# A change to a kernel

A Trainium2 kernel in raw Bass. Each change is traced through the code before it is run; then its result is given, and at the end why.

## The inputs

From the reference program:

~~~python
kernel_name = 'mk_prb_d1_jaxref_r8_603534'
_drawn_inputs = setup_inputs
def setup_inputs(seed: int=0):
    np.random.seed(seed)
    _w = jnp.asarray
    def _L0_attn_setup():
        import jax, jax.numpy as jnp
        import numpy as np
        N_HEAD = 16
        MIN_CTX = 32
        FULL_CTX = 128
        def _pruning_ratio(T):
            if T < MIN_CTX:
                return 1.0
            if T >= FULL_CTX:
                return 0.2
            progress = (T - MIN_CTX) / (FULL_CTX - MIN_CTX)
            return 0.5 - 0.3 * progress
        key = jax.random.key(seed)
        ks = jax.random.split(key, 3)
        B, T, C = (2, 256, 128)
        x = jax.random.normal(ks[0], (B, T, C), jnp.float32)
        w_attn = jax.random.normal(ks[1], (3 * C, C), jnp.float32) * 0.02
        b_attn = jnp.zeros((3 * C,), jnp.float32)
        w_proj = jax.random.normal(ks[2], (C, C), jnp.float32) * 0.02
        b_proj = jnp.zeros((C,), jnp.float32)
        return {'x': x, 'w_attn': w_attn, 'b_attn': b_attn, 'w_proj': w_proj, 'b_proj': b_proj}
    _L0_attn_in = _L0_attn_setup()
    def _L0_ffn_setup():
        import jax, jax.numpy as jnp
        import numpy as np
        B, S, D_MODEL, D_FF, E, R, TOP_K = (4, 256, 128, 512, 8, 16, 2)
        key = jax.random.key(seed)
        ks = jax.random.split(key, 9)
        sd = 1.0 / np.sqrt(D_MODEL)
        return {'hidden_states': jax.random.normal(ks[0], (B, S, D_MODEL), jnp.float32), 'wi': jax.random.normal(ks[1], (D_FF, D_MODEL), jnp.float32) * sd, 'bi': jax.random.normal(ks[2], (D_FF,), jnp.float32) * 0.01, 'wo': jax.random.normal(ks[3], (D_MODEL, D_FF), jnp.float32) * (1.0 / np.sqrt(D_FF)), 'bo': jax.random.normal(ks[4], (D_MODEL,), jnp.float32) * 0.01, 'lora_A': jax.random.normal(ks[5], (E, R, D_MODEL), jnp.float32) * sd, 'lora_B': jax.random.normal(ks[6], (E, D_FF, R), jnp.float32) * 0.02, 'gate_w': jax.random.normal(ks[7], (E, D_MODEL), jnp.float32) * sd, 'gate_b': jax.random.normal(ks[8], (E,), jnp.float32) * 0.01}
    _L0_ffn_in = _L0_ffn_setup()
    _d = {'L0_attn_x': _L0_attn_in['x'], 'L0_attn_w_attn': _L0_attn_in['w_attn'], 'L0_attn_b_attn': _L0_attn_in['b_attn'], 'L0_attn_w_proj': _L0_attn_in['w_proj'], 'L0_attn_b_proj': _L0_attn_in['b_proj'], 'L0_ffn_wi': _L0_ffn_in['wi'], 'L0_ffn_bi': _L0_ffn_in['bi'], 'L0_ffn_wo': _L0_ffn_in['wo'], 'L0_ffn_bo': _L0_ffn_in['bo'], 'L0_ffn_lora_A': _L0_ffn_in['lora_A'], 'L0_ffn_lora_B': _L0_ffn_in['lora_B'], 'L0_ffn_gate_w': _L0_ffn_in['gate_w'], 'L0_ffn_gate_b': _L0_ffn_in['gate_b']}
    _x0 = _d['L0_attn_x']
    _d['L0_attn_x'] = jax.random.normal(jax.random.fold_in(jax.random.key(seed), 1), (8, 512, 128), dtype=_x0.dtype)
    del _x0
    return _d
def setup_inputs(seed=0):
    import zlib
    import numpy as np
    out = dict(_drawn_inputs(seed))
    spreads = {'L0_attn_b_attn': (0.0, 0.531), 'L0_attn_b_proj': (0.0, 0.1)}
    factors = {'L0_attn_w_attn': 8.0,
     'L0_attn_w_proj': 3.586,
     'L0_ffn_bi': 8.0,
     'L0_ffn_bo': 6.371,
     'L0_ffn_gate_b': 23.412}
    for name, (base, spread) in spreads.items():
        noise = np.random.default_rng([zlib.crc32(name.encode()), seed]).standard_normal(out[name].shape)
        drawn = base * np.exp(spread * noise) if base else spread * noise
        out[name] = jnp.asarray(drawn.astype(out[name].dtype))
    for name, factor in factors.items():
        out[name] = (out[name] * factor).astype(out[name].dtype)
    return out
~~~

## The kernel

This version passes the check below. Parts that the changes do not touch are left out, as marked.

~~~python
from contextlib import ExitStack
import concourse.bass as bass
from concourse import mybir
F32 = mybir.dt.float32
BF16 = mybir.dt.bfloat16
ALU = mybir.AluOpType
ACT = mybir.ActivationFunctionType
AX = mybir.AxisListType.X
P = 128
B, T, C = 8, 512, 128
XN = 3
NH, HD = 16, 8
NA = T // P
HALF = ((0, 1), (2, 3))
FF, NE, R = 512, 8, 16
NF = FF // P
KEEP = max(1, int(T * 0.2)) - 1
SCALE = 1.0 / HD ** 0.5
EPS = 1e-5
BIG = 1.0e30
MARK = -3.0e38
FAST = 2
SLACK = 8 * FAST
ROUNDS_IN = 3
REACH = 0.36
PART = 0.6
AIM = KEEP - SLACK / 2 + 0.5
PADS = SLACK
ROUNDS = -(-KEEP // 8)
WIDE = PADS + T
VW = HD + 1
OW = 32
HALF_OW = OW // 2
PAIR = 41
OUT_COLS = HALF_OW * NH
Q_PART = (0, 0, 1, 1, 0, 2)
K_PART = (0, 1, 0, 1, 2, 0)
ROWS = 96
UNITS = [(a, h, 4 // w) for a, w in ((0, 1), (1, 2), (2, 4), (3, 4)) for h in range(0, NH, 4 // w)]
NU = len(UNITS)
LAST = [max(u for u in range(NU) if UNITS[u][0] == a) for a in range(NA)]
HEADS_TO = [sum(x[2] for x in UNITS[:u + 1]) for u in range(NU)]
OFF = [P * a * (a + 1) // 2 for a in range(NA + 1)]
FOFF = [sum(T - P * x for x in range(c)) for c in range(NA + 1)]
NS_RING, NT_RING, NM_RING = 3, 2, 2
NBANKS = NM_RING + NT_RING + NS_RING + 1
NA_RING, NP_RING = 7, 6
LAG_T, LAG_P = 4, 5
OUT_LAG = 0
TAIL = 13
QUAD = 4
GROUPS = NH // QUAD
GROUP_OF = [GROUPS * a + h // QUAD for a, h, g in UNITS]
ORDER = [8 * (i // 8) + 2 * (i % 4) + i % 8 // 4 for i in range(NH)]
ENDS_GROUP = [u + 1 == NU or GROUP_OF[u + 1] != GROUP_OF[u] for u in range(NU)]
PLACE_OF = {(a, h + j): (u, (a + 1) * j) for u, (a, h, g) in enumerate(UNITS) for j in range(g)}
NG = NA * GROUPS
def ffn_jobs(z, masks, hidden, downs):
    return [("z", z, "act"), ("mask0", masks[0], "dve"), ("mask1", masks[1], "dve")] + \
        [(f"h{f}{j}", hidden[f] + j, "act") for f in range(NF) for j in range(2)] + \
        [("down0", downs[0], "dve"), ("down1", downs[1], "dve")]
FIRST_FFN = ffn_jobs(6, (17, 19), (22, 24, 27, 30), (34, 36))
FFN_JOBS = ffn_jobs(4, (8, 8), (15, 18, 21, 23), (29, 31))
OT_AT, YT_AT, PROJ_AT = (19, 50), (22, 52), (40, 55)
ATT_JOBS = [(f"ot{a}", OT_AT[a], "dve") for a in range(2)] + [(f"yt{a}", YT_AT[a], "act") for a in range(2)] + \
    [("proj0", PROJ_AT[0], "dve"), ("proj1", PROJ_AT[1], "dve")]
AHEAD = 26
FIRST_AT = {
# ... lines 69 to 77 left out
SECOND_AT = {
# ... lines 79 to 81 left out
PREP_AT = {
# ... lines 83 to 91 left out
PREP_JOBS = [("xt", "act"), ("q", "act"), ("k", "act"), ("v0", "act"), ("v1", "act")] + \
    [(f"s{c}", "act") for c in range(NA)] + [(f"f{a}", "dve") for a in range(NA)] + [("flag", "dve")]
NW, NW_SMALL = 6, 7
HEAD_JOBS = [("q0", 0, 3 - AHEAD), ("k0", 0, 3 - AHEAD), ("q0", 1, 23 - AHEAD), ("k0", 1, 23 - AHEAD)]
WEIGHT_JOBS = [("w_attn", 0), ("small", 9), ("rows", 9), ("w_in", 20), ("w_out", 20), ("lora_b", 20)]
BIAS_AT = -13
# ... lines 98 to 105 left out
        self.at, self.number, self.bank, self.before, self.reads = {}, {}, {}, {}, {}
        self.last = {}
# ... lines 108 to 131 left out
    def slot(self, name, m):
        if m == 0:
            return FIRST_AT[name] - AHEAD
        if m == 1 and name in SECOND_AT:
            return SECOND_AT[name]
        return PREP_AT[name] + NU * (m - 1)
def build(nc, x, w_attn, b_attn, w_proj, b_proj, wi, bi, wo, bo, lora_a, lora_b, gate_w, gate_b, out):
    ctx = ExitStack()
    with ctx:
        def sb(name, shape, dt=F32):
            return ctx.enter_context(nc.sbuf_tensor(name, shape, dt))
        def sem(name):
            return ctx.enter_context(nc.semaphore(name))
        ident = sb("ident", [P, P])
        ident16 = sb("ident16", [P, P], BF16)
        ones = sb("ones", [P, T])
        causal = sb("causal", [P, P])
        minus_half = sb("minus_half", [P, NA])
        half_mark = sb("half_mark", [P, 1])
        not_first = sb("not_first", [P, 2])
        rank = sb("rank", [P, NA, NE])
        ar = sb("ar", [P, NA_RING, T])
        raw = ar[:, :, :].rearrange("p n t -> p (n t)")
        raw_attn = raw[:, 0:384].rearrange("p (t c) -> p t c", t=3)
        raw_wi = raw[:, 384:896].rearrange("p (f c) -> p f c", f=NF)
# ... lines 157 to 182 left out
        xs = sb("xs", [P, XN, NA, C])
        stats = sb("stats", [P, NA, 6])
        mv = sb("mv", [P, NA, 2])
        minus_mean = sb("minus_mean", [P, NA])
        shift = sb("shift", [P, NA])
        var = sb("var", [P, NA])
        rstd = sb("rstd", [P, NA])
        xn = sb("xn", [P, NA, C])
        xnt = sb("xnt", [C, 2, T])
        qk32 = sb("qk32", [P, 2, T])
        parts = sb("parts", [P, 2, 3, T], BF16)
        qs = sb("qs", [ROWS, 2, NH, T], BF16)
        ks = sb("ks", [ROWS, 2, NH, T], BF16)
        first_heads = sb("first_heads", [ROWS, 2, T], BF16)
        va = sb("va", [P, 2, NA, NH // 2 * PAIR + VW])
        ft = sb("ft", [P, FOFF[NA]])
        nf = sb("nf", [P, OFF[NA]])
        work = sb("work", [P, NA, WIDE])
        s0_place = ((0, 0), (1, 0), (2, 0), (1, 3 * P))
        def s0(j, lo, hi):
            row, at = s0_place[j]
            return work[:, row, at + lo:at + hi]
        greatest = sb("greatest", [P, NA])
        damp = sb("damp", [P, NA])
        cut = sb("cut", [P, NA])
        above = sb("above", [P, NA])
        step_to = sb("step_to", [P, NA])
        count = sb("count", [P, NA])
# ... lines 211 to 229 left out
        hot = sb("hot", [P, 2, NA, NE])
        best = sb("best", [P, 3, NA])
        den = sb("den", [P, NA])
        vsum = sb("vsum", [P, 2, NA])
        hot_x = sb("hot_x", [P, 2, 2, NA, NE * R], BF16)
        z = sb("z", [P, T])
        zm = sb("zm", [P, 2, T])
        rest = zm
        h = sb("h", [P, 4, T])
        hsum = sb("hsum", [P, NF, T])
        bias_part = hsum[0:1, 0:3, :].rearrange("o f t -> o (f t)").bitcast(BF16)[:, 0:12 * C]\
            .rearrange("o (j q a c) -> o j q a c", j=2, q=3, a=2)
        down = sb("down", [P, NA, C])
        mx = sb("mx", [P, NA_RING, 4])
        pr = sb("pr", [P, NP_RING, T])
        rec = sb("rec", [P, 2 * NH])
        out_t = sb("out_t", [P, T])
        y = sb("y", [P, NA, NH, HD])
        yt = sb("yt", [P, NA, P])
        res = sb("res", [P, NA, C])
        head0 = [tile[0:HD, :, :].rearrange("d a c -> d (a c)") for tile in (res, down)]
        def bank(name):
            return ctx.enter_context(nc.psum_tensor(name, [P, 512], F32))
        ps_s = [bank(f"ps_s{i}") for i in range(NS_RING)]
        ps_t = [bank(f"ps_t{i}") for i in range(NT_RING)]
        ps_o = bank("ps_o")
# ... lines 256 to 271 left out
        h_sum, stored = s["h_sum"], s["stored"]
        dve_chain, pool_chain, act_chain, sel = s["dve_chain"], s["pool_chain"], s["act_chain"], s["sel"]
        zeroed, cut_set, counted, rested, parted = s["zeroed"], s["cut_set"], s["counted"], s["rested"], s["parted"]
        zeroed_1, w_first, w_rows, w_small = s["zeroed_1"], s["w_first"], s["w_rows"], s["w_small"]
        b_ready = s["b_ready"]
        again, limited, ruled, centred = s["again"], s["limited"], s["ruled"], s["centred"]
        x_d = x.rearrange("b (a p) c -> b p a c", p=P)
        out_d = out.rearrange("b (a p) c -> b p a c", p=P)
        def run_block():
            plan = Plan()
            def into(m):
                return m % 2
            at = plan.slot
            end = NU * B + TAIL
            def full(name, k):
                return plan.number[name, k] + 1
            def wait_full(eng, name, k):
                eng.wait_ge(m_full, full(name, k))
            def wait_read(eng, name, k):
                who, n = plan.reads[name, k]
                eng.wait_ge(act_read if who == "act" else dve_read, n)
            def groups_to(u):
                return NG * (u // NU) + GROUP_OF[u % NU] + 1
            def m_bank(name, k):
                return banks[plan.bank[name, k]]
            with nc.Block() as block:
                def store(sp, k, part):
                    wait_read(sp, ("proj0", "proj1")[part], k)
                    lo, hi = ((0, 2), (2, NA))[part]
                    sp.dma_start(out_d[bass.ds(k, 1), :, lo:hi, :].rearrange("o p a c -> p (o a) c"),
                                 res[:, lo:hi, :]).then_inc(stored, 16)
                @block.sync
                def _(sp):
                    def fetch(m):
                        if m >= 1:
                            sp.wait_ge(x_in, 16 * m)
                        if m >= XN:
                            wait_read(sp, "down1", m - XN)
                        sp.dma_start(xs[:, m % XN, :, :],
                                     x_d[bass.ds(m, 1)].rearrange("o p a c -> p (o a) c")).then_inc(x_in, 16)
                    def make_stacks(m):
                        if m >= 2:
                            sp.wait_ge(scored, NU * (m - 1))
                        else:
                            sp.wait_ge((zeroed, zeroed_1)[m], 2)
                        for lo, hi, done in ((0, 2 * P, halved), (2 * P, T, stacked)) if m == 0 else ((0, T, stacked),):
                            for t in range(2):
                                sp.wait_ge(split, 2 * m + t + 1)
                                stack, part = ((qs, Q_PART), (ks, K_PART))[t]
                                for j in range(len(part)):
                                    sp.dma_start(stack[8 * j:8 * j + 8, into(m), :, lo:hi],
                                                 parts[:, t, part[j], lo:hi]).then_inc(done, 16)
                    def make_first_heads(m):
                        wait_full(sp, "s3", m - 1)
                        sp.wait_ge(split, 2 * m + 2)
                        for j in range(len(Q_PART)):
                            lo, hi = Q_PART[j], 3 + K_PART[j]
                            sp.dma_start(first_heads[8 * j:8 * j + 8, :, :],
                                         parts[0:P:NH, :, :, :].rearrange("p t j c -> p (t j) c")[:, lo:hi + 1:hi - lo, :])\
                                .then_inc(topped, 16)
# ... lines 332 to 350 left out
                    for j in range(2):
                        sp.dma_start(bias_rows[0:3, j, :, :], bias_part[:, j, :, :, :]).then_inc(w_rows, 16)
                    make_stacks(1)
                    for k in range(B):
# ... lines 355 to 369 left out
                def _(pool):
                    chain = [0]
                    def link(ins):
                        chain[0] += 1
                        ins.then_inc(pool_chain, 1)
                        pool.wait_ge(pool_chain, chain[0])
                    link(nc.gpsimd.memset(ident[:, :], 0.0))
                    nc.gpsimd.affine_select(out=ident[:, :], in_=ident[:, :], compare_op=ALU.not_equal, fill=1.0,
                                            base=0, pattern=[[-1, P]], channel_multiplier=1).then_inc(const, 1)
                    link(nc.gpsimd.memset(minus_half[:, :], -0.5))
                    link(nc.gpsimd.memset(not_first[:, :], 1.0))
# ... lines 381 to 385 left out
                                                 fill=1.0, base=0, pattern=[[-1, P]], channel_multiplier=1))
                    link(nc.gpsimd.memset(causal[:, :], 0.0))
                    link(nc.gpsimd.affine_select(out=causal[:, :], in_=causal[:, :], compare_op=ALU.is_ge,
                                                 fill=-BIG, base=0, pattern=[[-1, P]], channel_multiplier=1))
                    link(nc.gpsimd.iota(query[:, :], pattern=[[P, NA]], base=1, channel_multiplier=1,
                                        allow_small_or_imprecise_dtypes=True))
                    link(nc.gpsimd.iota(pad_no[:, :, :], pattern=[[0, NA], [1, PADS]], base=KEEP - SLACK, channel_multiplier=0,
                                        allow_small_or_imprecise_dtypes=True))
                    link(nc.gpsimd.memset(first_heads[:, :, :].rearrange("p t c -> p (t c)").bitcast(F32), 0.0))
                    link(nc.gpsimd.memset(va[:, :, :, :], 1.0))
                    for p in range(NH // 2):
                        link(nc.gpsimd.memset(va[:, :, :, PAIR * p + HALF_OW:PAIR * p + HALF_OW + VW], 0.0))
                    nc.gpsimd.memset(half_mark[:, :], -MARK / 2).then_inc(const, 1)
                    def pool_prepares(n, t):
                        if n == 1 and t == at("root", 0):
                            for stack in (qs, ks):
                                nc.gpsimd.memset(stack[:, 1].rearrange("p h t -> p (h t)").bitcast(F32), 0.0)\
                                    .then_inc(zeroed_1, 1)
                        if t == at("root", n):
                            pool.wait_ge(varred, NA * (n + 1))
                            if n == 0:
                                pool.wait_ge(pool_chain, chain[0])
                            else:
                                pool.wait_ge(xn_done, NA * n)
                                pool.wait_ge(centred, n)
                            nc.gpsimd.tensor_scalar(minus_mean[:, :], mv[:, :, 0], -1.0, None, ALU.mult)\
                                .then_inc(pool_chain, 1)
                            link(nc.gpsimd.tensor_scalar(var[:, :], mv[:, :, 1], EPS, None, ALU.add))
                            chain[0] += 1
                            pool.wait_ge(pool_chain, chain[0])
                            nc.gpsimd.tensor_tensor(rstd[:, :], var[:, :], minus_half[:, :], ALU.pow).then_inc(rooted, 1)
                            pool.wait_ge(rooted, n + 1)
                            nc.gpsimd.tensor_tensor(shift[:, :], minus_mean[:, :], rstd[:, :], ALU.mult).then_inc(centred, 1)
                        for j in range(2):
                            if t == at(("rest_q", "rest_k")[j], n):
                                wait_read(pool, ("q", "k")[j], n)
                                if n >= 2:
                                    wait_full(pool, f"h{NF - 1}1", n - 2)
                                nc.gpsimd.tensor_tensor(rest[:, j, :], qk32[:, j, :], parts[:, j, 0, :], ALU.subtract)\
                                    .then_inc(rested, 1)
                            if t == at(("third_q", "third_k")[j], n):
                                pool.wait_ge(parted, 2 * n + j + 1)
                                nc.gpsimd.tensor_tensor(parts[:, j, 2, :], rest[:, j, :], parts[:, j, 1, :],
                                                        ALU.subtract).then_inc(split, 1)
                        for a in range(NA):
                            if t == at(f"s{a}", n):
                                wait_read(pool, f"s{a}", n)
                                edge = s0(a, 0, P)
                                nc.gpsimd.affine_select(out=edge, in_=edge, compare_op=ALU.is_gt, fill=0.0, base=0,
                                                        pattern=[[1, P]], channel_multiplier=-1).then_inc(ruled, 1)
                            if t == at(f"f{a}", n):
                                wait_read(pool, f"f{a}", n)
                                edge = nf[:, OFF[a] + P * a:OFF[a + 1]]
                                nc.gpsimd.tensor_tensor(edge, edge, causal[:, :], ALU.add).then_inc(nf_done, 1)
                            if t != at(f"mask_{a}", n):
                                continue
                            pool.wait_ge(limited, NA * n + a + 1)
                            edge = work[:, a, PADS + P * a:PADS + P * a + P]
                            link(nc.gpsimd.affine_select(out=edge, in_=edge, compare_op=ALU.not_equal, fill=0.0,
                                                         base=0, pattern=[[-1, P]], channel_multiplier=1))
                            if n >= 2:
                                pool.wait_ge(masked, NH * NA * (n - 1))
                            nc.gpsimd.tensor_tensor(mask[:, into(n), OFF[a]:OFF[a + 1]], nf[:, OFF[a]:OFF[a + 1]],
                                                    work[:, a, PADS:PADS + P * (a + 1)], ALU.subtract)\
                                .then_inc(mask_done, 1)
                    for t in range(-AHEAD, end):
                        k, o = divmod(t, NU)
                        if 0 <= k < B:
                            a, h0, g = UNITS[o]
                            w = P * (a + 1)
                            for j in range(g):
                                col = ar[:, t % NA_RING, w * j:w * j + w]
                                pool.wait_ge(masked, NH * NA * k + HEADS_TO[o] - g + j + 1)
                                nc.gpsimd.tensor_scalar(col, col, -1.0, mx[:, t % NA_RING, j:j + 1], ALU.mult, ALU.add)\
                                    .then_inc(shifted, 1)
                        for n in range(B):
                            pool_prepares(n, t)
                        if 0 <= k < B:
                            for f in range(NF):
                                if o == dict((n, q) for n, q, _ in (FFN_JOBS if k else FIRST_FFN))[f"h{f}1"] + 1:
                                    wait_read(pool, f"h{f}1", k)
                                    if f == 0:
                                        if k >= 1:
                                            wait_full(pool, "down1", k - 1)
                                        else:
                                            pool.wait_ge(w_rows, 32)
                                    nc.gpsimd.tensor_tensor(hsum[:, f, :], h[:, 2 * (f % 2), :], h[:, 2 * (f % 2) + 1, :],
                                                            ALU.add).then_inc(h_sum, 1)
                @block.scalar
                def _(act):
                    chain = [0]
                    def link(ins):
                        chain[0] += 1
                        ins.then_inc(act_chain, 1)
                    def copy(dst, src, name, k, last=True, **kw):
                        ins = nc.scalar.activation(dst, src, ACT.Identity, **kw)
                        ins.then_inc(act_read if last else act_chain, 1)
# ... lines 483 to 509 left out
                    def act_prepares(n, t):
# ... lines 511 to 527 left out
                        for j in range(2):
                            if t == at(("second_q", "second_k")[j], n):
                                act.wait_ge(rested, 2 * n + j + 1)
                                nc.scalar.activation(parts[:, j, 1, :], rest[:, j, :], ACT.Identity).then_inc(parted, 1)
                        for a in range(NA):
# ... lines 533 to 551 left out
                    for t in range(-AHEAD, end):
                        k, o = divmod(t, NU)
                        for name, n in plan.at.get(t, []):
# ... lines 555 to 560 left out
                            elif name == "xt":
                                if n >= 2:
                                    wait_full(act, f"h{NF - 1}1", n - 2)
                                copy(xnt[:, into(n), :], m[:, :], name, n)
                            elif name in ("q0", "k0"):
                                j = ("q0", "k0").index(name)
                                wait_read(act, "w_attn", 0)
                                if n == 1:
                                    wait_full(act, "s3", 0)
                                copy(head0[j], m[0:HD, :], name, n, bias=b0_col[:, j:j + 1], scale=(SCALE, 1.0)[j])
                            elif name in ("q", "k"):
                                j = ("q", "k").index(name)
                                if n >= 1:
                                    act.wait_ge(split, 2 * n)
                                    act.wait_ge(stacked, 192 * n)
                                    act.wait_ge(halved, 192)
                                    if n >= 3:
                                        act.wait_ge(topped, 96 * (n - 2))
                                else:
                                    wait_read(act, "w_attn", 0)
                                copy(qk32[:, j, :], m[:, :], name, n, False, bias=bqk_col[:, j:j + 1],
                                     scale=(SCALE, 1.0)[j])
                                copy(parts[:, j, 0, :], m[:, :], name, n, bias=bqk_col[:, j:j + 1],
                                     scale=(SCALE, 1.0)[j])
                            elif name[0] == "s":
                                j = int(name[1])
                                if n >= 1:
                                    act.wait_ge(mask_done, NA * (n - 1) + s0_place[j][0] + 1)
                                else:
                                    act.wait_ge(const, 2)
                                w = T - P * j
                                nc.scalar.activation(s0(j, 0, w), m[:, 0:w], ACT.Relu,
                                                     scale=not_first[:, min(j, 1):min(j, 1) + 1]).then_inc(act_read, 1)
                            elif name in ("v0", "v1"):
                                if n >= 1:
# ... lines 596 to 605 left out
                                             m3[:, i, 0:P].rearrange("p (h s d) -> p h s d", s=2, d=HD)[:, :, s, :],
                                             name, n, False)
                                copy(no_bias[:, both, :], m3[:, :, P:P + NE], name, n)
                            elif name == "z":
                                if n >= 1:
                                    wait_read(act, "mask1", n - 1)
                                copy(z[:, :], m[:, :], name, n)
                            elif name[0] == "h":
                                f, j = int(name[1]), int(name[2])
                                if NF * n + f >= 2:
                                    act.wait_ge(h_sum, NF * n + f - 1)
                                if n == 0:
                                    wait_read(act, "small", 0)
                                nc.scalar.activation(h[:, 2 * (f % 2) + j, :], m[:, :], ACT.Relu, bias=bi_col[:, f:f + 1])\
                                    .then_inc(act_read, 1)
                            elif name[0:2] == "yt":
                                a = int(name[2])
                                if n >= 1:
                                    wait_full(act, f"proj{a}", n - 1)
                                copy(yt[:, 2 * a:2 * a + 2, :].rearrange("p a t -> p (a t)"), m[:, 0:2 * P], name, n)
                        u = t - LAG_T
                        if 0 <= u < NU * B:
                            a, h0, g = UNITS[u % NU]
                            act.wait_ge(turned, u + 1)
                            if u >= NP_RING:
                                act.wait_ge(summed, groups_to(u - NP_RING))
                            w = P * (a + 1) * g
                            nc.scalar.activation(pr[:, u % NP_RING, 0:w], ps_t[u % NT_RING][:, 0:w], ACT.Exp, scale=-1.0)\
                                .then_inc(weighed, 1)
                        for kk in range(B):
                            for a in (1, 3):
                                if t == NU * kk + LAST[a] + LAG_P + OUT_LAG:
                                    act.wait_ge(summed, NG * kk + GROUPS * (a + 1))
                                    if 2 * kk + a // 2 >= 1:
                                        wait_full(act, f"ot{1 - a // 2}", kk - (a < 2))
                                    nc.scalar.activation(out_t[:, :], ps_o[:, :], ACT.Identity).then_inc(taken, 1)
                        for n in range(B):
                            act_prepares(n, t)
                @block.tensor
                def _(pe):
                    def fill(name, n):
                        if plan.before[name, n] is not None:
                            wait_read(pe, *plan.before[name, n])
# ... lines 649 to 749 left out
                        elif name[0:4] == "down":
                            pe.wait_ge(h_sum, NF * (n + 1))
                            if n == 0:
                                wait_read(pe, "w_out", 0)
                                pe.wait_ge(w_rows, 32)
                            lo, hi = HALF[int(name[4])][0], HALF[int(name[4])][-1] + 1
                            nc.tensor.matmul(m[:, P * lo:P * hi], ones16[:, :],
# ... lines 757 to 782 left out
                    def wait_early(bank):
                        for i, one in enumerate(banks):
                            if one is bank and i in plan.last:
                                wait_read(pe, *plan.last[i])
                    def score(u):
# ... lines 788 to 796 left out
                        else:
                            kk, oo = divmod(u - NS_RING, NU)
                            pe.wait_ge(masked, NH * NA * kk + HEADS_TO[oo])
                        for j in range(g):
                            last = nc.tensor.matmul(ps_s[u % NS_RING][:, w * j:w * j + w], qs[:, k % 2, ORDER[h0 + j], P * a:P * a + P],
                                                    ks[:, k % 2, ORDER[h0 + j], 0:w], start=True, stop=True)
                        last.then_inc(scored, 1)
                    def turn(u):
                        k, o = divmod(u, NU)
                        a, h0, g = UNITS[o]
                        pe.wait_ge(shifted, NH * NA * k + HEADS_TO[o])
                        if u < NT_RING:
                            wait_early(ps_t[u])
                        else:
                            pe.wait_ge(weighed, u - NT_RING + 1)
                        for j in range(g * (a + 1)):
                            last = nc.tensor.transpose(ps_t[u % NT_RING][:, P * j:P * j + P],
                                                       ar[:, u % NA_RING, P * j:P * j + P], ident[:, :])
                        last.then_inc(turned, 1)
                    def weigh(u):
                        k, o = divmod(u, NU)
                        a, h0, g = UNITS[o]
                        group = GROUP_OF[o] % GROUPS
                        pe.wait_ge(weighed, u + 1)
                        if group == 0 and a % 2 == 0 and 2 * k + a // 2 >= 1:
                            pe.wait_ge(taken, 2 * k + a // 2)
                        elif group == 0 and a == 0:
                            wait_early(ps_o)
                            wait_read(pe, "v1", 0)
                        block, odd = divmod(group, 2)
                        col = OUT_COLS * (a % 2) + P * block
                        for c in range(a + 1):
                            for j in range(QUAD):
                                hh = QUAD * group + j
                                unit, at = PLACE_OF[a, hh]
                                at = P * (at + c)
                                from_v = PAIR * (ORDER[hh] // 2) + HALF_OW * odd
                                last = nc.tensor.matmul(ps_o[OW * j:OW * j + OW, col:col + P],
                                                        va[:, k % 2, c, from_v:from_v + OW],
                                                        pr[:, (NU * k + unit) % NP_RING, at:at + P],
                                                        start=(c == 0 and odd == 0), stop=(c == a and odd == 1))
                        last.then_inc(summed, 1)
                    for t in range(-AHEAD, end):
                        if 0 <= t < NU * B:
                            score(t)
                        if 0 <= t - LAG_T < NU * B:
                            turn(t - LAG_T)
# ... lines 844 to 848 left out
                def _(dve):
                    chain = [0]
                    mark = {}
                    def link(ins):
                        chain[0] += 1
                        ins.then_inc(dve_chain, 1)
                        dve.wait_ge(dve_chain, chain[0])
                    def constants():
                        nc.vector.memset(ones[:, :], 1.0).then_inc(w_prep, 1)
                        nc.vector.memset(ks[:, 0].rearrange("p h t -> p (h t)").bitcast(F32), 0.0).then_inc(zeroed, 1)
                        for e in range(NE):
                            link(nc.vector.memset(rank[:, :, e:e + 1], float(NE - e)))
                        dve.wait_ge(const, 2)
                        link(nc.vector.reciprocal(reach[:, :], query[:, :]))
                        link(nc.vector.tensor_scalar(reach[:, :], reach[:, :], REACH * KEEP, 1.0, ALU.mult, ALU.min))
                        link(nc.vector.tensor_scalar(reach[:, 2:4], reach[:, 2:4], float(2 ** ROUNDS_IN), None, ALU.mult))
                        link(nc.vector.tensor_scalar(all_low[:, :], query[:, :], KEEP + 0.5, None, ALU.is_lt))
                        link(nc.vector.tensor_scalar(not_low[:, :], query[:, :], KEEP + 0.5, None, ALU.is_gt))
                        for a in range(NA):
                            link(nc.vector.memset(ft[:, FOFF[a]:FOFF[a] + 1], 0.0))
                            link(nc.vector.memset(row_len[:, a:a + 1], float(P * (a + 1))))
                            link(nc.vector.memset(damp[:, a:a + 1], (1.0 - PART) / (1 if a < 2 else 2)))
                    def bias_parts():
                        dve.wait_ge(w_small, 16 * NW_SMALL)
                        wait_read(dve, "rows", 0)
                        link(nc.vector.tensor_tensor(bias2[:, 0, :], bias2[:, 0, :], v_row[:, :], ALU.add))
                        link(nc.vector.tensor_scalar(bias2[:, 1, :], bias2[:, 1, :], 2.0, None, ALU.mult))
                        for part in range(3):
                            link(nc.vector.tensor_copy(bias_part[:, :, part, 0, :], bias2[:, :, :]))
                            if part < 2:
                                link(nc.vector.tensor_tensor(bias2[:, :, :], bias2[:, :, :], bias_part[:, :, part, 0, :],
                                                             ALU.subtract))
                        link(nc.vector.memset(bias_rows[:, :, :, :], 0.0))
                        for a in range(1, 2):
                            link(nc.vector.tensor_copy(bias_part[:, :, :, a, :], bias_part[:, :, :, 0, :]))
                        nc.vector.memset(ones16[:, :], 1.0).then_inc(w_prep, 1)
                    def moments_step(n, i):
# ... lines 886 to 896 left out
                        mark["moments"] = chain[0]
                    def wide(col):
                        return col.rearrange("p (a o) -> p a o", o=1).to_broadcast([P, NA, NE])
                    def route_step(n, i):
                        if i < 0:
# ... lines 902 to 906 left out
                            nc.vector.tensor_tensor(logit[:, :, :], no_bias[:, :, :],
                                                    gate_rows[:, :].rearrange("p (o e) -> p o e", o=1)
                                                    .to_broadcast([P, NA, NE]), ALU.add).then_inc(dve_chain, 1)
                            chain[0] += 1
                            mark["route"] = chain[0]
# ... lines 912 to 950 left out
                        else:
                            dve.wait_ge(dve_chain, mark["share"])
                            ins = nc.vector.scalar_tensor_tensor(
                                out=vsum[:, c, :], in0=expd[:, :, NE:NE + 1].rearrange("p a o -> p (a o)"), scalar=1.0,
                                in1=den[:, :], op0=ALU.add, op1=ALU.mult)
                        ins.then_inc(dve_chain, 1)
                        chain[0] += 1
                        mark["share"] = chain[0]
                    def forget(n, j):
                        if j == 0 and n >= 1:
                            wait_full(dve, f"f{NA - 1}", n - 1)
                        w = T - P * j
                        dve.wait_ge(ruled, NA * n + j + 1)
                        nc.vector.tensor_tensor_scan(ft[:, FOFF[j] + 1:FOFF[j] + w], ones[:, 0:w - 1],
                                                     s0(j, 0, w - 1), 0.0, ALU.mult, ALU.add)\
                            .then_inc(scanned, 1)
                    def search_start(n):
                        dve.wait_ge(dve_read, plan.reads[f"f{NA - 1}", n][1])
                        nc.vector.tensor_tensor(cut[:, :], greatest[:, :], reach[:, :], ALU.mult).then_inc(cut_set, 1)
                    def search_count(n, r):
                        dve.wait_ge(cut_set, (ROUNDS_IN + 1) * n + r + 1)
                        if r == 0:
                            dve.wait_ge(nf_done, NA * (n + 1))
                            if n >= 1:
# ... lines 975 to 982 left out
                    def search_step(n, r, i):
# ... lines 984 to 990 left out
                        elif i == 2:
                            dve.wait_ge(dve_chain, mark["search"])
                            if r < 2:
                                nc.vector.scalar_tensor_tensor(out=cut[:, :], in0=step_to[:, :], scalar=AIM, in1=cut[:, :],
                                                               op0=ALU.mult, op1=ALU.mult).then_inc(cut_set, 1)
                                return
                            ins = nc.vector.scalar_tensor_tensor(out=step_to[:, :], in0=step_to[:, :], scalar=PART * AIM,
                                                                 in1=damp[:, :], op0=ALU.mult, op1=ALU.add)
                        else:
                            dve.wait_ge(dve_chain, mark["search"])
                            nc.vector.tensor_tensor(cut[:, :], cut[:, :], step_to[:, :], ALU.mult).then_inc(cut_set, 1)
                            return
                        ins.then_inc(dve_chain, 1)
                        chain[0] += 1
                        mark["search"] = chain[0]
                    def under_threshold(n, tiles):
                        if 0 in tiles:
                            dve.wait_ge(cut_set, (ROUNDS_IN + 1) * (n + 1))
                            link(nc.vector.scalar_tensor_tensor(out=cut[:, :], in0=all_low[:, :], scalar=-BIG / 10,
                                                                in1=cut[:, :], op0=ALU.mult, op1=ALU.add))
                        for a in tiles:
                            chain[0] += 1
                            nc.vector.tensor_scalar(work[:, a, PADS:PADS + P * (a + 1)], nf[:, OFF[a]:OFF[a + 1]],
                                                    cut[:, a:a + 1], None, ALU.is_ge, ALU.add,
                                                    accum_out=count[:, a:a + 1]).then_inc(dve_chain, 1)
                        mark["reach"] = chain[0]
                    def reach_step(i):
                        dve.wait_ge(dve_chain, mark["reach"])
                        if i == 0:
                            nc.vector.scalar_tensor_tensor(out=over[:, :], in0=count[:, :], scalar=SLACK / 2 - KEEP,
                                                           in1=not_low[:, :], op0=ALU.add, op1=ALU.mult).then_inc(dve_chain, 1)
                            nc.vector.tensor_tensor(pads01[:, :, :], pad_no[:, :, :],
                                                    count[:, :].rearrange("p (a o) -> p a o", o=1)
                                                    .to_broadcast([P, NA, PADS]), ALU.is_lt).then_inc(dve_chain, 1)
                        elif i == 1:
                            nc.vector.tensor_tensor(over[:, :], over[:, :], over[:, :], ALU.mult).then_inc(dve_chain, 1)
                            nc.vector.tensor_scalar(work[:, :, 0:PADS], pads01[:, :, :], 3.1e38, MARK, ALU.mult, ALU.add)\
                                .then_inc(dve_chain, 1)
# ... lines 1029 to 1034 left out
                    def marks(tiles):
                        for a in tiles:
                            chain[0] += 1
                            data = work[:, a, PADS:PADS + P * (a + 1)]
                            nc.vector.scalar_tensor_tensor(out=data, in0=data, scalar=MARK, in1=nf[:, OFF[a]:OFF[a + 1]],
                                                           op0=ALU.mult, op1=ALU.add).then_inc(dve_chain, 1)
                        dve.wait_ge(dve_chain, chain[0])
                    def eight_largest(tiles):
                        dve.wait_ge(dve_chain, chain[0])
                        for a in tiles:
                            chain[0] += 1
                            nc.vector.max(top8[:, a, :], work[:, a, 0:PADS + P * (a + 1)]).then_inc(dve_chain, 1)
                    def replace_largest(tiles):
                        dve.wait_ge(dve_chain, chain[0])
                        for a in tiles:
                            chain[0] += 1
                            row = work[:, a, 0:PADS + P * (a + 1)]
                            nc.vector.match_replace(row, top8[:, a, :], row, MARK).then_inc(dve_chain, 1)
                    def rounds_from_scratch(n):
                        wait_full(dve, "flag", n)
                        nc.vector.tensor_reduce(flag[:, :], m_bank("flag", n)[0:1, 0:NA], AX, ALU.add).then_inc(dve_read, 1)
                        dve.wait_ge(dve_read, plan.reads["flag", n][1])
                        dve.wait_ge(dve_chain, chain[0])
                        link(nc.vector.tensor_copy(flag_i[:, :], flag[:, :]))
                        again_from(0, 2 if n == 0 else NA)
                    def again_from(lo, hi):
                        failed = dve.value_load(flag_i[0:1, 0:1])
                        with dve.If(failed > 0):
                            dve.sem_clear(again)
                            nc.vector.memset(work[:, lo:hi, 0:PADS], MARK).then_inc(again, 1)
                            dve.wait_ge(again, 1)
                            nc.vector.memset(work[:, lo:hi, 0:8 * ROUNDS - KEEP], 1.0e37).then_inc(again, 1)
                            for a in range(lo, hi):
                                nc.vector.tensor_copy(work[:, a, PADS:PADS + P * (a + 1)], nf[:, OFF[a]:OFF[a + 1]])\
                                    .then_inc(again, 1)
                            dve.wait_ge(again, 2 + hi - lo)
                            with dve.Fori(0, ROUNDS):
                                dve.sem_clear(again)
                                for a in range(lo, hi):
                                    nc.vector.max(top8[:, a, :], work[:, a, 0:PADS + P * (a + 1)]).then_inc(again, 1)
                                for a in range(lo, hi):
                                    dve.wait_ge(again, a - lo + 1)
# ... lines 1077 to 1214 left out
                def _(sp):
                    for one in s.values():
                        sp.sem_clear(one)
        run_block()
_INS = ['L0_attn_x', 'L0_attn_w_attn', 'L0_attn_b_attn', 'L0_attn_w_proj', 'L0_attn_b_proj', 'L0_ffn_wi', 'L0_ffn_bi',
        'L0_ffn_wo', 'L0_ffn_bo', 'L0_ffn_lora_A', 'L0_ffn_lora_B', 'L0_ffn_gate_w', 'L0_ffn_gate_b']
def kernel(**inputs):
# ... lines 1222 to 1227 left out
    for name in _INS:
        a = _np.ascontiguousarray(inputs[name])
        arrays[f"in_{name}"] = a
        args.append(nc.dram_tensor(f"in_{name}", a.shape, _mybir.dt.from_np(a.dtype), kind="ExternalInput").ap())
    out = nc.dram_tensor("out", (8, 512, 128), _mybir.dt.float32, kind="ExternalOutput").ap()
# ... lines 1233 to 1236 left out
~~~

## The check

Each version is built for the chip and then run in the instruction-level simulator with its race detector on. The run must end, and the outputs must be finite and agree with the reference within bounds. A version can fail by a data race, a semaphore race, a deadlock, NaN or inf, wrong values, a read of memory that it has not written, or a refusal by the build. The simulator fills memory that was never written with NaN and refuses most reads of bytes that still belong to an earlier tile.

## Change 1, to the kernel above

~~~diff
--- before.py
+++ after.py
@@ -44,13 +44,13 @@
 FOFF = [sum(T - P * x for x in range(c)) for c in range(NA + 1)]
 NS_RING, NT_RING, NM_RING = 3, 2, 2
 NBANKS = NM_RING + NT_RING + NS_RING + 1
-NA_RING, NP_RING = 7, 6
+NA_RING, NP_RING = 7, 11
 LAG_T, LAG_P = 4, 5
 OUT_LAG = 0
 TAIL = 13
-QUAD = 4
-GROUPS = NH // QUAD
-GROUP_OF = [GROUPS * a + h // QUAD for a, h, g in UNITS]
+QUAD, OCT = 4, 8
+GROUPS = NH // OCT
+GROUP_OF = [GROUPS * a + h // OCT for a, h, g in UNITS]
 ORDER = [8 * (i // 8) + 2 * (i % 4) + i % 8 // 4 for i in range(NH)]
 ENDS_GROUP = [u + 1 == NU or GROUP_OF[u + 1] != GROUP_OF[u] for u in range(NU)]
 PLACE_OF = {(a, h + j): (u, (a + 1) * j) for u, (a, h, g) in enumerate(UNITS) for j in range(g)}
@@ -144,7 +144,7 @@
             return ctx.enter_context(nc.semaphore(name))
         ident = sb("ident", [P, P])
         ident16 = sb("ident16", [P, P], BF16)
-        ones = sb("ones", [P, T])
+        ones = sb("ones", [P, P])
         causal = sb("causal", [P, P])
         minus_half = sb("minus_half", [P, NA])
         half_mark = sb("half_mark", [P, 1])
@@ -189,16 +189,14 @@
         rstd = sb("rstd", [P, NA])
         xn = sb("xn", [P, NA, C])
         xnt = sb("xnt", [C, 2, T])
-        qk32 = sb("qk32", [P, 2, T])
         parts = sb("parts", [P, 2, 3, T], BF16)
         qs = sb("qs", [ROWS, 2, NH, T], BF16)
         ks = sb("ks", [ROWS, 2, NH, T], BF16)
         first_heads = sb("first_heads", [ROWS, 2, T], BF16)
         va = sb("va", [P, 2, NA, NH // 2 * PAIR + VW])
-        ft = sb("ft", [P, FOFF[NA]])
         nf = sb("nf", [P, OFF[NA]])
         work = sb("work", [P, NA, WIDE])
-        s0_place = ((0, 0), (1, 0), (2, 0), (1, 3 * P))
+        s0_place = ((0, 1), (1, 1), (2, 1), (1, 3 * P + 2))
         def s0(j, lo, hi):
             row, at = s0_place[j]
             return work[:, row, at + lo:at + hi]
@@ -236,7 +234,9 @@
         zm = sb("zm", [P, 2, T])
         rest = zm
         h = sb("h", [P, 4, T])
+        qk32 = h
         hsum = sb("hsum", [P, NF, T])
+        ft = hsum[:, :, :].rearrange("p f t -> p (f t)")
         bias_part = hsum[0:1, 0:3, :].rearrange("o f t -> o (f t)").bitcast(BF16)[:, 0:12 * C]\
             .rearrange("o (j q a c) -> o j q a c", j=2, q=3, a=2)
         down = sb("down", [P, NA, C])
@@ -430,9 +430,9 @@
                         for a in range(NA):
                             if t == at(f"s{a}", n):
                                 wait_read(pool, f"s{a}", n)
-                                edge = s0(a, 0, P)
-                                nc.gpsimd.affine_select(out=edge, in_=edge, compare_op=ALU.is_gt, fill=0.0, base=0,
-                                                        pattern=[[1, P]], channel_multiplier=-1).then_inc(ruled, 1)
+                                edge = s0(a, -1, P)
+                                nc.gpsimd.affine_select(out=edge, in_=edge, compare_op=ALU.is_gt, fill=0.0, base=-1,
+                                                        pattern=[[1, P + 1]], channel_multiplier=-1).then_inc(ruled, 1)
                             if t == at(f"f{a}", n):
                                 wait_read(pool, f"f{a}", n)
                                 edge = nf[:, OFF[a] + P * a:OFF[a + 1]]
@@ -465,6 +465,8 @@
                                 if o == dict((n, q) for n, q, _ in (FFN_JOBS if k else FIRST_FFN))[f"h{f}1"] + 1:
                                     wait_read(pool, f"h{f}1", k)
                                     if f == 0:
+                                        if k + 1 < B:
+                                            wait_full(pool, f"f{NA - 1}", k + 1)
                                         if k >= 1:
                                             wait_full(pool, "down1", k - 1)
                                         else:
@@ -574,6 +576,8 @@
                                     act.wait_ge(split, 2 * n)
                                     act.wait_ge(stacked, 192 * n)
                                     act.wait_ge(halved, 192)
+                                    if n >= 2:
+                                        act.wait_ge(h_sum, NF * (n - 1))
                                     if n >= 3:
                                         act.wait_ge(topped, 96 * (n - 2))
                                 else:
@@ -612,6 +616,7 @@
                                 copy(z[:, :], m[:, :], name, n)
                             elif name[0] == "h":
                                 f, j = int(name[1]), int(name[2])
+                                act.wait_ge(rested, 2 * min(n + 2, B))
                                 if NF * n + f >= 2:
                                     act.wait_ge(h_sum, NF * n + f - 1)
                                 if n == 0:
@@ -823,15 +828,15 @@
                         elif group == 0 and a == 0:
                             wait_early(ps_o)
                             wait_read(pe, "v1", 0)
-                        block, odd = divmod(group, 2)
-                        col = OUT_COLS * (a % 2) + P * block
+                        col = OUT_COLS * (a % 2) + P * group
                         for c in range(a + 1):
-                            for j in range(QUAD):
-                                hh = QUAD * group + j
+                            for j in range(OCT):
+                                hh = OCT * group + j
+                                quarter, odd = j % QUAD, j // QUAD
                                 unit, at = PLACE_OF[a, hh]
                                 at = P * (at + c)
                                 from_v = PAIR * (ORDER[hh] // 2) + HALF_OW * odd
-                                last = nc.tensor.matmul(ps_o[OW * j:OW * j + OW, col:col + P],
+                                last = nc.tensor.matmul(ps_o[OW * quarter:OW * quarter + OW, col:col + P],
                                                         va[:, k % 2, c, from_v:from_v + OW],
                                                         pr[:, (NU * k + unit) % NP_RING, at:at + P],
                                                         start=(c == 0 and odd == 0), stop=(c == a and odd == 1))
@@ -865,7 +870,6 @@
                         link(nc.vector.tensor_scalar(all_low[:, :], query[:, :], KEEP + 0.5, None, ALU.is_lt))
                         link(nc.vector.tensor_scalar(not_low[:, :], query[:, :], KEEP + 0.5, None, ALU.is_gt))
                         for a in range(NA):
-                            link(nc.vector.memset(ft[:, FOFF[a]:FOFF[a] + 1], 0.0))
                             link(nc.vector.memset(row_len[:, a:a + 1], float(P * (a + 1))))
                             link(nc.vector.memset(damp[:, a:a + 1], (1.0 - PART) / (1 if a < 2 else 2)))
                     def bias_parts():
@@ -957,12 +961,15 @@
                         chain[0] += 1
                         mark["share"] = chain[0]
                     def forget(n, j):
-                        if j == 0 and n >= 1:
-                            wait_full(dve, f"f{NA - 1}", n - 1)
+                        if j == 0 and n == 1:
+                            wait_full(dve, f"f{NA - 1}", 0)
+                            dve.wait_ge(w_rows, 32)
+                        elif j == 0 and n >= 2:
+                            wait_full(dve, "down1", n - 2)
                         w = T - P * j
                         dve.wait_ge(ruled, NA * n + j + 1)
-                        nc.vector.tensor_tensor_scan(ft[:, FOFF[j] + 1:FOFF[j] + w], ones[:, 0:w - 1],
-                                                     s0(j, 0, w - 1), 0.0, ALU.mult, ALU.add)\
+                        nc.vector.tensor_tensor_scan(ft[:, FOFF[j]:FOFF[j] + w], ones[:, 0:1].to_broadcast([P, w]),
+                                                     s0(j, -1, w - 1), 0.0, ALU.mult, ALU.add)\
                             .then_inc(scanned, 1)
                     def search_start(n):
                         dve.wait_ge(dve_read, plan.reads[f"f{NA - 1}", n][1])
~~~

### Trace

1. The hunks, in order.
- Constants: `NP_RING` 6 to 11 (`pr` grows); `OCT` = 8, `GROUPS` 4 to 2, `NG` 16 to 8 (`summed`, `ENDS_GROUP`).
- `ones` shrinks to [P, P].
- `qk32` and `ft` lose their tensors; `s0_place` offsets shift in `work`.
- `qk32 = h`; `ft` is a flat view of `hsum`, which also holds `bias_part`.
- Pool: the `s` edge widens to column -1.
- Pool: the first `hsum` write waits for `f3` of k+1.
- ACT: q/k copies wait on `h_sum`.
- ACT: h writes wait on `rested`.
- PE `weigh`: eight heads per group into `ps_o`, loop order c, then j.
- DVE: the memsets of `ft` column 0 go.
- DVE `forget`: new waits; the scan covers w columns with a broadcast `ones`.

2. Does `weigh` still accumulate in `ps_o`? The output is `ps_o[OW * quarter:OW * quarter + OW, col:col + P]`, one 32-partition quadrant; `col` is 0, 128, 256 or 384. Flags: `start=(c == 0 and odd == 0), stop=(c == a and odd == 1)`. Quadrant 0, a=1, group 0, col 256: c=0, j=0 (start, clears the bank's bits on quadrant 0, overwrites); c=0, j=4 (adds); c=1, j=0 (adds); c=1, j=4 (adds, stop). The Trainium skill, "PSUM — Partial Sum Buffer", states that a starting matmul clears bits but not data over bank × written quadrants, and that matmuls start and complete in program order. Group 1's start at col 384 follows all of group 0 in the PE stream, so it clears only finished sums. Starts in other quadrants leave quadrant 0 alone. The sum holds.

3. Same heads in the same places? Before: group g4, block = g4//2, odd = g4%2, head 4·g4+j in quadrant j. Now group = block, head 8·group+4·odd+quarter: the same head, quadrant, column and `from_v`. Only the order of additions differs.

4. `pr` ring and `summed`. For a=0 a unit holds 4 heads (group = 2 units), a=1 holds 2 (4 units), a=2 and 3 hold 1 (8 units); NU = 4+8+16+16 = 44. The 8 units of a group fit 11 slots. ACT overwrites slot u%11 after `summed >= groups_to(u - 11)`. Worst case, u-11 first in an a=2 group: units 12..19, u=23. The group's weigh is tied to its last unit 19 plus `LAG_P` = 24 (the call is in lines left out; `LAST[a] + LAG_P` on ACT agrees). ACT's exp of u=23 sits at t=27, after 24, and weigh needs `weighed >= 20`, issued at t=23. No cycle. `NG * kk + GROUPS * (a + 1)` gives 4 and 8 for kk=0, matching two increments per a. `group == 0` still picks the first group for the `taken` wait.

5. Space per partition: `ones` −1536, `qk32` −4096, `ft` −5120 (FOFF[4] = 1280 floats), `pr` +5×2048 = +10240. Net −512 bytes.

6. `s0` geometry, WIDE = 528. s0(0,-1..512) is row 0, columns 0..512; s0(1) row 1, 0..384; s0(2) row 2, 0..256; s0(3) row 1, 385..513. No overlap, all under 528. The select computes −1 + i − p > 0 for i=0..128; with c=i−1 that is c > p as before, and i=0 is always filled with 0.0. The scan's first output is then 0, replacing the removed memsets, and later outputs match the old ones. `ones[:, 0:1].to_broadcast` is a step-0 SBUF read from partition 0, like the other input; other uses of `ones` wider than P, if any, are in lines left out.

7. Is column -1 written before the in-place select reads it on n=0? These are `work` row 0 col 0, row 1 col 0, row 2 col 0 and row 1 col 385. ACT writes only `s0(j, 0, w)`: row 1 columns 1..384 and 386..513. The other printed writers of `work` (`under_threshold`, `reach_step`, `marks`, `replace_largest`, `again_from`, Pool's `mask_` select) come after `f3`, so after the select. On n=0 the select's input holds never-written bytes at these four columns, unless lines left out clear `work`. The value is discarded for `fill=0.0`, so no NaN spreads, but the read access pattern covers unwritten memory. Before the change the edge lay wholly inside ACT's write. The suspicion stays open as a read of unwritten memory.

8. Column -1 for n≥1. DVE wrote and read column 0 in n−1 (pads). Pool does `wait_read(pool, f"s{a}", n)`; ACT waited `mask_done` for that row, which Pool raised after `limited`. That chain already covered column 0 when ACT wrote it. Column 385 of row 1 lies beyond PADS+256 = 272 and is touched only by Pool and `forget`. Ordered.

9. `qk32` on `h[:, 0:2]`. Writes of q/k for n wait `h_sum >= 4(n−1)`: all four sums of batch n−2 have read `h`. h writes of batch n wait `rested >= 2·min(n+2, 8)`: n=0 gives 4, n=6 and 7 give 16, the total. Pool's reads of `qk32` for n+1 are done. For n=0 and 1 no h write precedes, since h of batch 0 waits on rested 4. Same-engine overwrite on ACT is ordered through those waits. Whether `rest_k` of n+1 stands early enough depends on `PREP_AT` and `SECOND_AT`, left out; the existing `wait_full(pool, f"h{NF - 1}1", n - 2)` shows prep n following FFN n−2.

10. `ft` on `hsum` (floats 0..1279; `bias_part` takes partition 0, floats 0..1535). `forget` n≥2 waits `down1` of n−2 full, so PE has read `hsum`; the dropped `f3` n−1 wait is implied, since Pool wrote `hsum` of n−2 only after `f3` of n−1. Pool's write for k waits `f3` of k+1, whose fill reads `ft`. For n=1: `f3` of 0 and `w_rows >= 32`.

11. `forget(0, j)` has no such wait, and `bias_parts` writes `bias_part` on DVE over the same bytes, with the DMA to `bias_rows` reading them. `BIAS_AT` = −13, but `bias_parts` waits on "rows" (`WEIGHT_JOBS` 9) and the slot convention and `FIRST_AT` are left out. If `bias_parts` runs before PE's `f` jobs of batch 0 have read `ft`, the printed text shows no `wait_full(dve, "f3", 0)` in it; an order could come through `wait_read(dve, "rows", 0)` or DVE's own read of `f3`. If it runs before `forget(0, 0)`, the DMA read is unordered against the scan. The printed lines neither close nor prove this.

12. Weighing. PSUM order, ring depth, space and the `qk32` alias close. Two suspicions remain. The step 7 read happens on every schedule, at the first `s0` select of batch 0, but its output is discarded by the fill. The step 11 overlap is possible only, and hangs on unseen slots. By order of meeting, the select's read of unwritten `work` columns comes first and is the only one certain from printed lines; the forecast is a read of never-written memory, with a pass the close alternative if the filled lane is tolerated, and a race on `hsum` third.

Verdict before the run: it reads memory that it has not written, or goes out of bounds (chance of passing: 42 in 100).

### Result

The version read memory that it had not written, or went out of bounds.

~~~text
RuntimeError: Attempt to read data for sbuf tensor work (id: 48) accessed memory that's partially uninitialized
~~~

## Trying a fix

Step 7 found this fault: the message's `work` is the select's tensor, "partially uninitialized" because its in-place read of `s0(a, -1, P)` includes never-written column -1. Pool has to write those four columns once, before batch 0, without touching ACT's columns.

~~~diff
--- before.py
+++ after.py
@@ -396,4 +396,6 @@
                     for p in range(NH // 2):
                         link(nc.gpsimd.memset(va[:, :, :, PAIR * p + HALF_OW:PAIR * p + HALF_OW + VW], 0.0))
+                    for j in range(NA):
+                        link(nc.gpsimd.memset(s0(j, -1, 0), 0.0))
                     nc.gpsimd.memset(half_mark[:, :], -MARK / 2).then_inc(const, 1)
                     def pool_prepares(n, t):
~~~

The four memsets cover row 0, 1 and 2 at column 0 and row 1 at column 385, disjoint from the ACT writes. `link` completes them before any select, and `ruled` orders later DVE writes after them. No space is added, and `const` keeps its count. The main remaining risk is step 11's overlap of `ft` with `bias_part` on `hsum`, then the unseen slots behind the `h` alias; a pass is likely. Chance of passing: 77 in 100.

The patched version passed the check.

The run confirms that writing the four columns once is enough for the check; the patched version was not run on a chip. The patch only quiets the check: the select puts 0.0 there with or without it. It costs four linked memsets and gives up no part of the change. "Pool has to write" is too strong: another engine's write, ordered before the select, would do. The overlap in step 11 raised no report, which does not prove its order.

## Why change 1 failed

The deciding rule comes from the message: every byte of an `affine_select`'s input pattern must have been written, even if its value is dropped. Before the change, `s0(a, 0, P)` lay inside ScalarE's write, so the in-place select met only written bytes. By the code only the checker objects; on a chip this is not run.

The trace in hindsight. Step 7 decided it, with the right four columns. Its proviso, "unless lines left out clear `work`", is settled as far as the message reaches: at least one of them was still unwritten when it was read.

Step 10 is false in "`bias_part` takes partition 0, floats 0..1535". The slice `[:, 0:12 * C]` follows `bitcast(BF16)`, so it holds 1536 bf16 values, floats 0..767. It still overlaps `ft`.

The patched version keeps the `ft`/`bias_part` overlap of step 11 unchanged, and the race detector reported nothing. The ordering likely comes from left-out slots or waits, and the chip is not run.

Steps 4, 6, 9, 10 and 11 rested partly on left-out lines: the `weigh` call, other uses of `ones`, `PREP_AT`, `SECOND_AT`, the fill of the `f` jobs and `FIRST_AT`.

To carry over. When a change widens or shifts what an instruction reads, in place or not, list each new column and find its writer before the first read. For the check, a column that an `affine_select` always replaces by `fill` is still part of the input read.
